# A change to a kernel

A Trainium2 kernel in raw Bass. Each change is traced through the code before it is run; then its result is given, and at the end why.

## The inputs

From the reference program:

~~~python
kernel_name = 'mk_prb_d1_jaxref_r4_a33c2a'
~~~

The reference program's inputs, by name, type and shape:

~~~text
L0_attn_x: float32 [4, 2048, 256]
L0_attn_wq1: float32 [128, 128]
L0_attn_bq1: float32 [128]
L0_attn_wk1: float32 [128, 128]
L0_attn_bk1: float32 [128]
L0_attn_wv1: float32 [128, 128]
L0_attn_bv1: float32 [128]
L0_attn_wo1: float32 [128, 128]
L0_attn_bo1: float32 [128]
L0_attn_wq2: float32 [128, 128]
L0_attn_bq2: float32 [128]
L0_attn_wk2: float32 [128, 128]
L0_attn_bk2: float32 [128]
L0_attn_wv2: float32 [128, 128]
L0_attn_bv2: float32 [128]
L0_attn_wo2: float32 [128, 128]
L0_attn_bo2: float32 [128]
L0_attn_g1: float32 [128]
L0_attn_be1: float32 [128]
L0_attn_g2: float32 [128]
L0_attn_be2: float32 [128]
L0_attn_w_ff1: float32 [1024, 256]
L0_attn_b_ff1: float32 [1024]
L0_attn_w_ff2: float32 [256, 1024]
L0_attn_b_ff2: float32 [256]
L0_attn_g_ff: float32 [256]
L0_attn_be_ff: float32 [256]
L0_ffn_W1: float32 [256, 1024]
L0_ffn_b1: float32 [1024]
L0_ffn_W2: float32 [1024, 256]
L0_ffn_b2: float32 [256]
~~~

## The kernel

This version passes the check below. Parts that the changes do not touch are left out, as marked.

~~~python
import numpy as np
import concourse.bass as bass
from concourse import mybir
from contextlib import ExitStack, contextmanager
B, S, D = 4, 2048, 256
DH = D // 2
HEADS, DK = 8, 16
FF = 1024
EPS = 1e-5
ALPHA, BETA = 0.1, 0.1
P = 128
TILES = S // P
CHUNK = 512
CHUNKS = S // CHUNK
CT = CHUNK // P
GROUPS = 2
GH = HEADS // GROUPS
ROW = P // GH
HB = FF // P
# ... lines 20 to 25 left out
ROWS = STACK + 2
PARTS = 2
PAIRS = HEADS // 2
HALF = P // 2
HOLT_ROWS = P // 4 + 2 * (CT - 1)
# ... lines 31 to 37 stand in the diff
    _at += _w
N_COLS = _at
ACT_TURN, ACT_HOLT, ACT_VALUES, ACT_BACK = 0, 4, (6, 10), 8
ACT_USES = 12
SAMPLE = 16
MAX_TILES = SLOT // (HEADS * SAMPLE)
MAX_USES = {"sample": TILES * HEADS * SAMPLE // SLOT, "all": HEADS * TILES * 2}
UNITS = GROUPS * CHUNKS
# ... lines 46 to 51 stand in the diff
HALF_TOK = HT * P
HALVES = TILES // HT
X_GROW, Y_GROW, W_GROW = 8.0, 4.0, 64.0
# ... lines 55 to 62 stand in the diff
    def __init__(self, new):
        self.x_in = [new(f"x_in_{cc}") for cc in range(CHUNKS)]
        self.xn_ready = new("xn_ready")
# ... lines 66 to 83 left out
        self.pv_done = new("pv_done")
        self.o_read = new("o_read")
        self.out_made = new("out_made")
        self.out_read = new("out_read")
# ... lines 88 to 101 left out
        self.step = new("dve_steps")
# ... lines 103 to 108 left out
    def settle(self, wait=None):
        (wait or self.eng.wait_ge)(*(() if wait is None else (self.eng,)), self.sem, self.base + self.n)
# ... lines 111 to 167 left out
def build(nc, x, packed, w_ff, w_ffn, out):
    f32, bf16, i32, f32r, f16 = mybir.dt.float32, mybir.dt.bfloat16, mybir.dt.int32, mybir.dt.float32r, mybir.dt.float16
    ALU, ACT, AX = mybir.AluOpType, mybir.ActivationFunctionType, mybir.AxisListType
    ds = bass.ds
    ctx = ExitStack()
    with ctx:
        def sb(name, shape, dt=f32):
            return ctx.enter_context(nc.sbuf_tensor(name, shape, dt))
# ... lines 176 to 182 stand in the diff
        shared_end = nc.sbuf_base
        def c(name):
            return con[:, COLS[name][0]:COLS[name][1]]
# ... lines 186 to 188 left out
        bv = c("bv")
        wo = c("wo").rearrange("p (a g n) -> p a g n", a=2, g=GROUPS)
# ... lines 191 to 194 left out
        carry_state = c("carry_state")[0:2, :]
# ... lines 196 to 206 left out
        def hold(eng, semaphore, value):
            eng.wait_ge(semaphore, value)
            eng.sem_inc(held, 1)
# ... lines 210 to 223 left out
        def fast_programs():
            xn = sb("xn", [P, TILES, D])
            resid = sb("resid", [P, TILES, D])
            xt_parts = sb("xt_parts", [P, 2, 2, S], f16)
            v_sb = sb("v_sb", [P, 2, TILES, HEADS, DK + 1])
            p_sb = sb("p_sb", [P, 4, SLOT])
            k_st = sb("k_st", [P, PAIRS, S], f16)
# ... lines 231 to 238 stand in the diff
            hid_one = sb("hid_one", [P, HALF_TOK])
            second = sb("second", [P, 2, HT, D])
            area = sb("area", [P, 4 * SLOT])
            k_diag = sb("k_diag", [P, HEADS, SAMPLE], f16)
# ... lines 243 to 270 left out
            p_half = p_sb[:, :, :].rearrange("p i n -> p (i n)").bitcast(f16)
            k_parts = p_half[:, 0:PARTS * S].rearrange("p (i s) -> p i s", i=PARTS)
# ... lines 273 to 278 stand in the diff
            USES, SAVES = joint.uses, joint.act_saves
            assert opening.uses == USES and USES % 4 == 0 and MAX_USES["sample"] == 2 and opening.act_saves == SAVES
# ... lines 281 to 298 left out
            stack_in = [sem(f"stack_in_{g}") for g in range(GROUPS)]
# ... lines 300 to 308 left out
            pv_done = sem("pv_done")
            o_read = sem("o_read")
            att_ready = sem("att_ready")
            out_made = sem("out_made")
            out_read = sem("out_read")
# ... lines 314 to 316 left out
            net2_made = sem("net2_made")
            net2_read = sem("net2_read")
# ... lines 319 to 349 left out
            def fill(eng, a, pairs, stack, parts, which, landed):
                n = pairs.stop - pairs.start
                rows_ = slice(2 * DK * pairs.start, 2 * DK * pairs.stop)
                for half in range(2):
                    for r, part in enumerate(parts):
                        src = part_dram[a, which, part, rows_, :].rearrange("(n h d) s -> h d n s", h=2, d=DK)[half]
                        at = HALF * half + DK * r
                        eng.dma_start(stack[at:at + DK, pairs, :], src).then_inc(landed, 16)
# ... lines 358 to 363 left out
            def sync_program(sp):
# ... lines 365 to 449 left out
                sp.wait_ge(second_out, 16 * (HALVES * B + 2))
                sp.wait_ge(stored, 16 * (CHUNKS * B + 2))
            def pool_program(pool):
# ... lines 453 to 461 left out
                def residual(b):
                    hold(pool, work_read, b * USES + joint.back + 2 + 4)
                    pool.wait_ge(ff_read, CHUNKS * b + 2)
                    pool.tensor_tensor(resid[:, :, :], xn[:, :, :], rows("bo", TILES), ALU.add).then_inc(xn_used, 1)
# ... lines 466 to 472 stand in the diff
                def first_y(b, cc):
                    n = CHUNKS * b + cc
                    y4 = resid[:, CT * cc:CT * (cc + 1), :]
                    pool.wait_ge(y_normal, n + 1)
                    pool.tensor_tensor(y4, y4, rows("gamma", CT), ALU.mult).then_inc(y_scaled, 1)
                    pool.wait_ge(y_scaled, n + 1)
                    pool.tensor_tensor(y4, y4, rows("beta", CT), ALU.add).then_inc(y_ready, 1)
# ... lines 480 to 505 left out
                for a in range(2):
                    pool.memset(v_sb[:, a, :, :, DK:DK + 1], 1.0).then_inc(v_ones_made, 1)
                pool.wait_ge(consts_in, 16)
                pool.tensor_scalar(b1_grown[:, :], c("b1"), X_GROW * W_GROW, None, ALU.mult).then_inc(bias_grown, 1)
                pool.tensor_scalar(bf_grown[:, :], c("b_ff1"), Y_GROW * W_GROW, None, ALU.mult).then_inc(bias_grown, 1)
                pool.wait_ge(ones_out, 16 * HEADS)
                batches_in_line(pool, first, middle, last)
            def scalar_program(act):
                def prologue(b, before=None):
# ... lines 515 to 540 left out
                    def values(a):
                        for i in range(2):
                            copy(order.v[a] + i, v_sb[:, a, 8 * i:8 * (i + 1), :, 0:DK],
                                 lambda flat: flat.rearrange("p (t h n) -> p t h n", t=8, n=DK)).then_inc(act_saved, 1)
# ... lines 545 to 580 left out
                def attention(b):
                    for n in range(UNITS2 * STEPS):
                        act.wait_ge(scores_made, UNITS2 * STEPS * b + n + 1)
                        if n % 2 == 0:
                            act.wait_ge(pv_done, UNITS2 * TILES * b + n // 2 + 1)
# ... lines 586 to 589 left out
                def nets(b, ahead=0):
                    for cc in range(CHUNKS):
                        n = CHUNKS * b + cc
                        act.wait_ge(net_done, n + 1)
                        for m in range(HB):
                            bank = slot[m // 2 % 2][:, (m % 2) * CHUNK:(m % 2 + 1) * CHUNK]
                            act.wait_ge(hid_made, HB * n + m + 1)
                            act.wait_ge(hid_ready, HB * n + m + 1)
# ... lines 598 to 618 left out
            def vector_program(dve):
                step = Steps(dve, dve_steps)
                def rsqrt(n):
                    v, r, t = rs[:, 0, 0:n], rs[:, 1, 0:n], rs[:, 2, 0:n]
                    step(dve.tensor_scalar(v, mv[:, 0:n, 1], EPS, None, ALU.add))
                    step.settle()
                    step(dve.tensor_scalar(t.bitcast(i32), v.bitcast(i32), 1, None, ALU.logical_shift_right))
                    step.settle()
                    step(dve.tensor_scalar(r.bitcast(i32), t.bitcast(i32), -1.0, float(0x5F3759DF), ALU.mult, ALU.add))
                    for _ in range(NEWTON):
                        step.settle()
                        step(dve.tensor_tensor(t, r, r, ALU.mult))
                        step.settle()
                        step(dve.scalar_tensor_tensor(t, t, -0.5, v, ALU.mult, ALU.mult))
                        step.settle()
                        step(dve.scalar_tensor_tensor(r, t, 1.5, r, ALU.add, ALU.mult))
                    step.settle()
# ... lines 636 to 650 left out
                def first_state(b):
                    dve.memset(state[0:2, 0, :], 0.0).then_inc(xn_ready, 1)
                    dve.wait_ge(xn_ready, b + 2)
                    dve.tensor_copy(state[0:1, 0, :], xn[0:1, 0, 0:DH]).then_inc(state_saved, 1)
                def first_layer_norm():
# ... lines 656 to 665 left out
                    dve.scalar_tensor_tensor(shift[:, half:], mv[:, half:, 0], -1.0, rs[:, 1, half:], ALU.mult, ALU.mult).then_inc(shift_made, 1)
# ... lines 667 to 673 left out
                    dve.wait_ge(x_in[q], 16 * (b + 1))
                    normalise([xn[:, t, :] for t in range(CT * q, CT * (q + 1))])
                    dve.sem_inc(normed, 1)
# ... lines 677 to 712 stand in the diff
                    n = HB * (HALVES * b + i) + k
                    bank = side[:, (k % 2) * HALF_TOK:(k % 2 + 1) * HALF_TOK]
                    dve.wait_ge(hid2_made, n + 1)
                    dve.tensor_scalar(hid_one[:, :], bank, b1_grown[:, k:k + 1], 0.0, ALU.add, ALU.max).then_inc(hid2_read, 1)
                    dve.wait_ge(hid2_read, n + 1)
                    step(dve.tensor_copy(hid_hi[:, k, :], hid_one[:, :]))
                    step.settle()
                    dve.tensor_tensor(hid_lo[:, k, :], hid_one[:, :], hid_hi[:, k, :], ALU.subtract).then_inc(hid2_ready, 1)
                    hold(dve, hid2_ready, n + 1)
                def second_tile(b, i, t):
                    n = HT * (HALVES * b + i) + t
                    tile = second[:, i % 2, t, :]
                    dve.wait_ge(second_in[i % 2], 16 * (HALVES // 2 * b + i // 2 + 1))
                    dve.wait_ge(net2_made, n + 1)
                    dve.scalar_tensor_tensor(tile, side[:, t * D:(t + 1) * D], 1.0 / (X_GROW * W_GROW * W_GROW), tile, ALU.mult, ALU.add)\
                        .then_inc(net2_read, 1)
                    dve.wait_ge(net2_read, n + 1)
                    dve.tensor_tensor(tile, tile, c("b2"), ALU.add).then_inc(second_ready, 1)
# ... lines 731 to 737 stand in the diff
                    dve.sem_inc(y_normal, 1)
                def first_y(b, cc):
                    y_stats(b, cc)
                    rsqrt(2 * CT)
                    y_normalised(b, cc)
                def low_y(b, cc, bank):
                    n = CHUNKS * b + cc
                    dve.wait_ge(yt_rounded, n + 1)
                    dve.scalar_tensor_tensor(yt_lo, bank[:, :], Y_GROW, yt_hi, ALU.mult, ALU.subtract).then_inc(yt_saved, 1)
                def finish(b, cc, halves=1):
# ... lines 748 to 752 left out
                    for h in range(halves):
# ... lines 754 to 760 left out
                        dve.scalar_tensor_tensor(o_part, slot[2 + cc % 2][:, :].rearrange("p (t n) -> p t n", t=CT)[:, tiles, :],
                                                 1.0 / (Y_GROW * W_GROW * W_GROW), resid[:, CT * cc:CT * (cc + 1), :][:, tiles, :],
                                                 ALU.mult, ALU.add).then_inc(ff_read if last_part else ff_half_read, 1)
# ... lines 764 to 773 left out
                        dve.tensor_tensor(o_part, o_part, x4[:, tiles, :], ALU.add).then_inc(o_ready if last_part else o_half_ready, 1)
                        if last_part:
                            dve.wait_ge(o_ready, n + 2)
                def prologue(b, before=None):
# ... lines 778 to 814 left out
                    def split(a, which, i):
# ... lines 816 to 819 left out
                        dve.scalar_tensor_tensor(parts[:, 1, lo:hi], slot[use % 4][:, :], bqk[:, 2 * a + which:2 * a + which + 1],
                                                 parts[:, 0, lo:hi], ALU.add, ALU.subtract).then_inc(parts_ready, 1)
                        dve.wait_ge(parts_ready, n)
                        dve.sem_inc(work_read, 1)
                    def sample_keys():
                        dve.tensor_tensor(k_diag[:, :, :], k_parts[:, 0:1, 0:S:S // SAMPLE].broadcast_to([P, HEADS, SAMPLE]),
                                          c("own").rearrange("p (h n) -> p h n", n=1).broadcast_to([P, HEADS, SAMPLE]),
                                          ALU.mult).then_inc(diag_ready, 1)
# ... lines 828 to 830 left out
                    def maxima(a):
                        for i in range(2):
                            made(order.max[a] + i)
                            dve.tensor_reduce(negmax[:, :, MAX_TILES * i:MAX_TILES * (i + 1)].rearrange("p h t -> p t h"),
                                              slot[(order.max[a] + i) % 4][:, :].rearrange("p (t h k) -> p t h k", h=HEADS, k=SAMPLE),
                                              AX.X, ALU.max, negate=True).then_inc(work_read, 1)
                    def turn(a):
# ... lines 838 to 841 left out
                        step(dve.tensor_scalar(negmax_t[:, 0, :], src, GROW ** -2, None, ALU.mult))
                        step.settle()
                        dve.scalar_tensor_tensor(negmax_t[:, 1, :], src, GROW ** -2, negmax_t[:, 0, :], ALU.mult, ALU.subtract)\
                            .then_inc(negmax_parts, 1)
# ... lines 846 to 852 stand in the diff
                        next_state(2)
                        attended(before, UNITS2 - 1)
# ... lines 855 to 869 left out
                    if before is None:
# ... lines 871 to 877 left out
                        dve.scalar_tensor_tensor(w_parts[:, 1], w_raw, W_GROW, w_parts[:, 0], ALU.mult, ALU.subtract).then_inc(w_split, 1)
# ... lines 879 to 897 left out
                    turn(1)
                    dve.sem_inc(work_read, 1)
# ... lines 900 to 906 stand in the diff
                        step(dve.tensor_scalar(part, part, limit ** 2, None, ALU.is_le))
                        step.settle()
                        step(dve.tensor_reduce(fine[:, col:col + 1], part, AX.X, ALU.min))
                        step.settle()
                def attention(b, next_norm):
                    for n in range(UNITS2):
                        i = n // 2
                        if n > 0:
                            evict(b, n - 1)
# ... lines 916 to 922 stand in the diff
                                invert(1)
                            hidden_half(b, i, 2)
                            if n > 0:
                                attended(b, n - 1)
                            hidden_half(b, i, 3)
# ... lines 928 to 953 stand in the diff
                                    first_state(b + 1)
                            if not next_norm and n == 1:
# ... lines 956 to 974 left out
                    nets(b)
                def last(b):
# ... lines 977 to 983 stand in the diff
                    check_sums(b, UNITS2 - 1)
                    add_projection(b, UNITS2 - 1)
                    first_y(b, CHUNKS - 1)
                    for cc in range(CHUNKS):
                        if cc + 1 < CHUNKS:
                            low_y(b, cc + 1, slot[2 + (cc + 1) % 2])
                        if cc + 1 == CHUNKS:
                            dve.tensor_reduce(all_fine[:, :], fine[:, :], AX.X, ALU.min).then_inc(added, 1)
                        finish(b, cc, 1 if cc + 1 < CHUNKS else 2)
                dve.sem_inc(work_read, 4)
                dve.sem_inc(o_read, 1)
# ... lines 995 to 1000 left out
                dve.tensor_scalar(c("wqk"), c("wqk"), GROW, None, ALU.mult).then_inc(grown, 1)
                dve.tensor_scalar(c("bqk"), c("bqk"), GROW, None, ALU.mult).then_inc(grown, 1)
                dve.wait_ge(grown, 2)
                dve.tensor_tensor(c("b2"), c("b2"), c("beta_ff"), ALU.add).then_inc(added, 1)
# ... lines 1005 to 1007 left out
                dve.scalar_tensor_tensor(wf_parts[:, 1], wf_raw, W_GROW, wf_parts[:, 0], ALU.mult, ALU.subtract).then_inc(wf_split, 1)
# ... lines 1009 to 1013 left out
                dve.tensor_reduce(least[:, :], slot[0][0:1, 0:P], AX.X, ALU.min).then_inc(added, 1)
                dve.wait_ge(second_out, 16 * (HALVES * B + 2))
                dve.wait_ge(stored, 16 * (CHUNKS * B + 2))
                dve.wait_ge(added, 3)
                dve.tensor_scalar(again[:, :], least[:, :], 0.5, None, ALU.is_lt).then_inc(flagged, 1)
            def tensor_program(pe):
                def narrow(out, lhs, rhs, start, stop):
                    for r in range(P // ROW):
                        mm = pe.matmul(out[ROW * r:ROW * (r + 1), :], lhs[:, ROW * r:ROW * (r + 1)], rhs, start=start, stop=stop,
# ... lines 1023 to 1044 stand in the diff
                        pe.wait_ge(net2_read, HT * h)
                    bank = side[:, (k % 2) * HALF_TOK:(k % 2 + 1) * HALF_TOK]
                    tok = slice(HALF_TOK * i, HALF_TOK * (i + 1))
                    for n, (w, src) in enumerate(((w1_hi, xt_hi), (w1_hi, xt_lo), (w1_lo, xt_hi))):
                        for f in range(2):
                            mm = narrow(bank, w[:, f, k * P:(k + 1) * P], src[:, f, tok], n + f == 0, n == 2 and f == 1)
                    mm.then_inc(hid2_made, 1)
                def second_out_part(b, i, k):
                    h = HALVES * b + i
# ... lines 1054 to 1061 stand in the diff
                        for n, (src, w) in enumerate(((hid_hi, w2_hi), (hid_hi, w2_lo), (hid_lo, w2_hi))):
                            mm = narrow(side[:, t * D:(t + 1) * D], src[:, m, t * P:(t + 1) * P], w[:, m, :],
                                        m == 0 and n == 0, m == HB - 1 and n == 2)
                    if first == HB - 2:
# ... lines 1066 to 1071 left out
                def prologue(b, before=None):
# ... lines 1073 to 1158 left out
                        pass
                    if before is not None:
                        pe.wait_ge(work_read, w0 + 4)
# ... lines 1162 to 1168 stand in the diff
                    project(0, 1)
                    values(0)
                    maxima(0)
# ... lines 1172 to 1183 left out
                        transpose_y(before, 0, slot[order.y % 4]).then_inc(work_made, 1)
                    for i in range(2):
                        transpose8(order.back + i, lambda t: xt[1][:, (8 * i + t) * P:(8 * i + t + 1) * P])
# ... lines 1187 to 1193 stand in the diff
                            elif g == 0:
                                hold(pe, k_first_in, 16 * K_LOADS * (b + 1))
# ... lines 1196 to 1199 left out
                        for n in (2 * kt, 2 * kt + 1):
                            at = STEPS * unit + n
                            pe.wait_ge(exp_done, UNITS2 * STEPS * b + at - 2 + 3)
                            if at == 2:
                                pe.wait_ge(ff_read, CHUNKS * b + 1)
                            for k in range(2):
                                pair, rows_ = GH // 2 * g + n % 2, slice(HALF * k, HALF * k + ROWS)
                                mm = pe.matmul(slot[at % 3][:, k * CHUNK:(k + 1) * CHUNK], k_st[rows_, pair, kt * P:(kt + 1) * P],
# ... lines 1208 to 1214 stand in the diff
                            if kt + 1 < TILES:
                                scores(unit, kt + 1)
                            elif unit + 1 < UNITS2:
# ... lines 1218 to 1224 stand in the diff
                                if unit == 0:
                                    pe.wait_ge(ff_read, CHUNKS * b + 2)
                            pe.wait_ge(exp_done, STEPS * u + 2 * kt + 2 + 3)
                            for j in range(GH):
# ... lines 1229 to 1232 left out
                            mm.then_inc(pv_done, 1)
# ... lines 1234 to 1243 left out
                def nets(b, following=None):
                    for cc in range(CHUNKS):
# ... lines 1246 to 1248 left out
                        for m in range(HB):
# ... lines 1250 to 1255 left out
                            pe.wait_ge(hid_read, HB * n + m + 1)
# ... lines 1257 to 1261 left out
                        if following is None and cc == 0:
                            out_projection(b, UNITS2 - 1)
                        for t in range(CT):
                            if t == CT - 1 and cc + 1 < CHUNKS:
# ... lines 1266 to 1272 stand in the diff
                                    pe.wait_ge(hid_ready, HB * n + m + 1 + 2)
                                for r, (src, w) in enumerate(((h_hi, wf2_hi), (h_hi, wf2_lo), (h_lo, wf2_hi))):
                                    mm = pe.matmul(bank[:, t * D:(t + 1) * D], src[:, m, t * P:(t + 1) * P], w[:, m, :],
                                                   start=(m == 0 and r == 0), stop=(m == HB - 1 and r == 2))
# ... lines 1277 to 1294 left out
                pe.sem_inc(pv_done, 2)
# ... lines 1296 to 1301 left out
        def general_programs():
# ... lines 1303 to 1311 left out
            att = xt
# ... lines 1313 to 1351 left out
            o_bank = [slot[3][:, i * CHUNK:(i + 1) * CHUNK] for i in range(2)]
# ... lines 1353 to 1363 left out
            def sync_program(sp):
# ... lines 1365 to 1383 left out
                def attended(b):
                    hold(sp, s.pv_done, 2 * UNITS * TILES * (b + 1) + 2)
# ... lines 1386 to 1404 left out
                sp.dma_start(ones_dram, q_st[0:2, 0:GH, :].bitcast(f32)).then_inc(ones_out, 16)
# ... lines 1406 to 1408 left out
                sp.wait_ge(s.second_out, 16 * CHUNKS * B)
                sp.wait_ge(s.stored, 16 * (CHUNKS * B + 1))
            def pool_program(pool):
# ... lines 1412 to 1418 left out
                def fill(a, g, stack, parts, which):
                    pairs = slice(GH // 2 * g, GH // 2 * (g + 1))
                    for half in range(2):
                        for r, part in enumerate(parts):
# ... lines 1423 to 1425 left out
                            pool.dma_start(raw(stack[at:at + DK, pairs, :]), src).then_inc(s.stack_in[g], 16)
# ... lines 1427 to 1446 left out
                def residual(b):
                    hold(pool, s.work_read, b * order.uses + order.branch[0]["back"] + 2 + 4)
                    pool.wait_ge(s.y_ready, CHUNKS * b + 1)
                    pool.tensor_tensor(resid[:, :, :], xn[:, :, :], rows("bo", TILES), ALU.add).then_inc(s.xn_used, 1)
# ... lines 1451 to 1467 left out
                pool.memset(q_st[0:2, 0:GH, :].bitcast(f32), GROW * GROW).then_inc(ones_made, 1)
                for a in range(2):
                    pool.memset(v_sb[:, a, :, :, DK:DK + 1], 1.0).then_inc(v_rest_made, 1)
                    pool.memset(v_sb[:, a, :, :, DK + 1:], 0.0).then_inc(v_rest_made, 1)
                pool.wait_ge(ones_out, 16)
                batches(pool, prologue, middle, last)
            def scalar_program(act):
# ... lines 1475 to 1500 left out
                def activate(b, cc, which):
# ... lines 1502 to 1504 left out
                    for m in range(HB):
                        act.wait_ge(s.hid_made, HB * n + m + 1)
                        act.activation(hidden[:, m, :], slot[m // 2 % 2][:, (m % 2) * CHUNK:(m % 2 + 1) * CHUNK], ACT.Relu,
                                       bias=bias[:, m:m + 1]).then_inc(s.hid_read, 1)
                def attention(b):
                    for n in range(2 * UNITS * STEPS):
                        act.wait_ge(s.scores_made, 2 * UNITS * STEPS * b + n + 1)
                        if n % 2 == 0:
                            act.wait_ge(s.pv_done, 2 * UNITS * TILES * b + n // 2 + 1)
# ... lines 1514 to 1536 left out
            def vector_program(dve):
                step = Steps(dve, s.step)
                def rsqrt(n):
                    v, r, t = rs[:, 0, 0:n], rs[:, 1, 0:n], rs[:, 2, 0:n]
                    step(dve.tensor_scalar(v, mv[:, 0:n, 1], EPS, None, ALU.add))
                    step.settle()
                    step(dve.tensor_scalar(t.bitcast(i32), v.bitcast(i32), 1, None, ALU.logical_shift_right))
                    step.settle()
                    step(dve.tensor_scalar(r.bitcast(i32), t.bitcast(i32), -1.0, float(0x5F3759DF), ALU.mult, ALU.add))
                    for _ in range(NEWTON):
                        step.settle()
                        step(dve.tensor_tensor(t, r, r, ALU.mult))
                        step.settle()
                        step(dve.scalar_tensor_tensor(t, t, -0.5, v, ALU.mult, ALU.mult))
                        step.settle()
                        step(dve.scalar_tensor_tensor(r, t, 1.5, r, ALU.add, ALU.mult))
                    step.settle()
# ... lines 1554 to 1568 left out
                def layer_norm(b):
# ... lines 1570 to 1573 left out
                    dve.tensor_copy(state[0:1, 0, :], xn[0:1, 0, 0:DH]).then_inc(s.state_saved, 1)
                def prologue(b, before=None):
# ... lines 1576 to 1597 left out
                    dve.wait_ge(s.o_read, 2 * UNITS * b + 2)
                    for a in range(2):
# ... lines 1600 to 1604 left out
                        def split(which, parts, first, halves=range(2)):
                            for i in halves:
                                lo, hi = i * SLOT, (i + 1) * SLOT
                                dve.wait_ge(s.first_part, 4 * br + 2 * which + i + 1)
                                dve.scalar_tensor_tensor(parts[:, 1, lo:hi], slot[(first + i) % 4][:, :], bqk[:, 2 * a + which:2 * a + which + 1],
                                                         raw(parts[:, 0, lo:hi]), ALU.add, ALU.subtract).then_inc(s.parts_ready, 1)
# ... lines 1611 to 1634 left out
                                dve.tensor_scalar(k_all[:, i, :], raw(k_parts[:, i, :]), c("own")[:, h:h + 1], None, ALU.mult)\
# ... lines 1636 to 1653 left out
                def attention(b, next_norm):
                    dve.wait_ge(s.second_out, 16 * CHUNKS * (b + 1))
                    den, rden = scratch[:, 0:CHUNK], scratch[:, CHUNK:]
# ... lines 1657 to 1682 left out
                def first_y(b, cc, y4=y4):
# ... lines 1684 to 1689 left out
                    dve.tensor_tensor(y4, y4, rows("beta", CT), ALU.add).then_inc(s.y_ready, 1)
                    dve.wait_ge(s.y_ready, n + 2)
                def finish(b, cc, number, y4=y4, bank=slot[2]):
# ... lines 1693 to 1695 left out
                    dve.tensor_tensor(o4, bank[:, :].rearrange("p (t n) -> p t n", t=CT), y4, ALU.add).then_inc(s.ff_read, 1)
# ... lines 1697 to 1704 left out
                    dve.tensor_tensor(o4, o4, x4, ALU.add).then_inc(s.o_ready, 1)
# ... lines 1706 to 1738 left out
                dve.sem_inc(s.o_read, 2)
                for semaphore in (s.second_ready, s.y_ready, s.ff_read, s.o_ready, s.out_read):
# ... lines 1741 to 1746 left out
            def tensor_program(pe):
                def prologue(b, before=None):
# ... lines 1749 to 1762 left out
                    for j in range(4):
# ... lines 1764 to 1766 left out
                        if j == 3:
                            pe.wait_ge(s.out_read, 2 * CHUNKS * b + 1)
# ... lines 1769 to 1834 left out
                def net_hidden(number, w1, src):
                    for m in range(HB):
                        pe.wait_ge(s.hid_read, HB * number + m + 1)
# ... lines 1838 to 1841 left out
                def net_out(number, sl, w2, between=None):
                    for t in range(CT):
                        if t == CT - 1 and between:
                            between()
                        for m in range(HB):
                            if t == 0:
                                pe.wait_ge(s.hid_read, HB * number + m + 1 + 4)
# ... lines 1849 to 1869 left out
                def slots_free(b):
                    pe.wait_ge(s.hid_read, HB * CHUNKS * (2 * b + 1) + 4)
                    pe.wait_ge(s.ff_read, CHUNKS * b + 1)
                    pe.wait_ge(s.second_ready, CHUNKS * (b + 1) + 1)
                def out_projection(b, a, i):
                    if i == 0:
                        pe.wait_ge(s.o_read, UNITS * (2 * b + a + 1) + 2)
                    pe.wait_ge(s.out_read, CHUNKS * (2 * b + a) + i + (1 if a == 0 else 0))
# ... lines 1878 to 1883 left out
                    mm.then_inc(s.out_made, 1)
                def attention(b):
                    def scores(unit, kt):
                        a, g, c_ = UNIT_LIST[unit]
                        if kt == 0 and c_ == 0:
                            hold(pe, s.stack_in[g], 16 * LOADS_WIDE * (2 * b + a + 1))
                        for n in (2 * kt, 2 * kt + 1):
                            at = STEPS * unit + n
                            pe.wait_ge(s.exp_done, 2 * UNITS * STEPS * b + at - 2 + 3)
                            for k in range(2):
                                pair, rows_ = GH // 2 * g + n % 2, slice(HALF * k, HALF * k + ROWS)
# ... lines 1895 to 1898 left out
                    for unit, (a, g, c_) in enumerate(UNIT_LIST):
                        u = 2 * UNITS * b + unit
                        for kt in range(TILES):
# ... lines 1902 to 1905 left out
                            if kt == 0:
                                pe.wait_ge(s.o_read, u + 1)
                                if unit == UNITS + 1:
                                    pe.wait_ge(s.out_read, CHUNKS * (2 * b + 1) + 1)
                            pe.wait_ge(s.exp_done, STEPS * u + 2 * kt + 2 + 3)
# ... lines 1911 to 1915 left out
                            mm.then_inc(s.pv_done, 1)
# ... lines 1917 to 1934 left out
                def last(b):
# ... lines 1936 to 1941 left out
                    pe.wait_ge(s.out_read, 2 * CHUNKS * B + 1)
# ... lines 1943 to 1946 left out
                pe.sem_inc(s.pv_done, 2)
# ... lines 1948 to 1994 left out
def kernel(**inputs):
# ... lines 1996 to 2000 left out
    def put(name, a):
        lo, hi = COLS[name]
        packed[:a.shape[0], lo:hi] = a.reshape(a.shape[0], hi - lo)
# ... lines 2004 to 2007 left out
    bv = np.zeros((GH, ROW, 2, GROUPS), np.float32)
    wo = np.zeros((GH, ROW, 2, GROUPS, DH), np.float32)
# ... lines 2010 to 2019 left out
    put("beta_ff", by_partition(get("be_ff")))
    put("b_ff2", by_partition(get("b_ff2")))
    put("b2", by_partition(v["L0_ffn_b2"]))
# ... lines 2023 to 2028 stand in the diff
    def net(w1, w2):
        return np.concatenate([w1.reshape(2, P, FF).transpose(1, 0, 2).reshape(P, -1),
                               w2.reshape(HB, P, D).transpose(1, 0, 2).reshape(P, -1)], 1)
# ... lines 2032 to 2042 left out
~~~

## The check

Each version is built for the chip and then run in the instruction-level simulator with its race detector on. The run must end, and the outputs must be finite and agree with the reference within bounds. A version can fail by a data race, a semaphore race, a deadlock, NaN or inf, wrong values, a read of memory that it has not written, or a refusal by the build. The simulator fills memory that was never written with NaN and refuses most reads of bytes that still belong to an earlier tile.

## Change 1, to the kernel above

~~~diff
--- before.py
+++ after.py
@@ -31,7 +31,8 @@
 _WIDTHS = [("wqk", 4 * P), ("bqk", 4), ("wv", 2 * DH), ("bv", 2 * GROUPS), ("wo", 2 * GROUPS * P),
            ("bo", 2 * DH), ("gamma", D), ("beta", D), ("gamma_ff", D), ("beta_ff", D), ("b_ff2", D), ("b2", D),
            ("b_ff1", HB), ("b1", HB), ("ident", P), ("holt", CHUNK), ("holt_state", 2 * CT), ("carry", CHUNK),
-           ("carry_state", 2), ("own", HEADS), ("holt_local", CT * HOLT_ROWS)]
+           ("carry_state", 2), ("own", HEADS), ("holt_local", CT * HOLT_ROWS),
+           ("wo_pair", 2 * DH), ("bv_pair", 2), ("own_rows", 2)]
 COLS, _at = {}, 0
 for _name, _w in _WIDTHS:
     COLS[_name] = (_at, _at + _w)
@@ -46,6 +47,8 @@
 UNITS2 = 2 * UNITS
 STEPS = 2 * TILES
 UNIT_LIST = [(a, g, c) for a in range(2) for g in range(GROUPS) for c in range(CHUNKS)]
+PAIRED_UNITS = [(a, g, c) for a in range(2) for c in range(CHUNKS) for g in range(GROUPS)]
+CHUNKS2 = 2 * CHUNKS
 K_LOADS, Q_LOADS = 2 * len(K_PART), 2 * (len(Q_PART) + 1)
 LOADS_WIDE = 2 * (len(K_PART) * 2 + 2)
 HT = 2
@@ -55,8 +58,8 @@
 WF1_LIMIT, BF_LIMIT, GAMMA_LIMIT, BETA_LIMIT = 0.2 * W_GROW, 5.0, 2.5, 1.5
 B1_LIMIT, W1_LIMIT, W2_LIMIT = 10.0, 0.45 * W_GROW, 900.0 * W_GROW
 NET_KTS, FIRST_NET_KTS, PROJECTION_KT = [0, 2, 4, 6, 10, 12, 14, 15], [6, 8, 10, 11, 12, 13, 14, 15], 8
-NORM_UNITS, Y_UNITS = [5, 7, 9, 11], {13: 0, 15: 2}
-O_ROWS = list(range(DK + 1)) + [DK] * (ROW - DK - 1)
+NORM_UNITS, Y_UNITS = [3, 5, 7, 9], {11: 0, 13: 1, 15: 2}
+O_ROWS = [list(range(DK + 1)) + [DK] * (ROW - DK - 1), [DK] * DK + list(range(DK))]
 NEWTON = 3
 RSQRT_STEPS = 3 + 3 * NEWTON
 class Semaphores:
@@ -176,7 +179,7 @@
         def dram(name, shape, dt):
             return nc.dram_tensor(name, shape, dt, kind="Internal").ap()
         con = sb("con", [P, N_COLS])
-        fine = sb("fine", [P, B * UNITS2 + 8])
+        fine = sb("fine", [P, B * CHUNKS2 + 8])
         all_fine = sb("all_fine", [P, 1])
         least = sb("least", [1, 1])
         again = sb("again", [1, 1], i32)
@@ -231,8 +234,8 @@
             q_st = sb("q_st", [P, PAIRS, S], f16)
             wf_parts = sb("wf_parts", [P, 2, 4 * SLOT], f16)
             w_parts = sb("w_parts", [P, 2, 4 * SLOT], f16)
-            att = sb("att", [P, 2, CHUNK])
-            o_sb = sb("o_sb", [P, CHUNK])
+            att = sb("att", [P, CHUNK])
+            o_sb = sb("o_sb", [P, 2, CHUNK])
             den = sb("den", [P, CHUNK])
             rden = sb("rden", [P, CHUNK])
             hid_parts = sb("hid_parts", [P, 2, HB, HALF_TOK], f16)
@@ -273,6 +276,8 @@
             q_parts = p_half[:, PARTS * S:2 * PARTS * S].rearrange("p (i s) -> p i s", i=PARTS)
             h_hi, h_lo = (p_half[:, i * HB * CHUNK:(i + 1) * HB * CHUNK].rearrange("p (m n) -> p m n", m=HB) for i in range(2))
             o_bank, side = slot[3][:, 0:CHUNK], slot[3][:, CHUNK:]
+            wo_pair = c("wo_pair").rearrange("p (a n) -> p a n", a=2)
+            bv_pair, own_rows = c("bv_pair"), c("own_rows")
             holt_local = c("holt_local").rearrange("p (t n) -> p t n", t=CT)
             holt_carry = con[0:HOLT_ROWS, COLS["carry"][0]:COLS["carry"][1]]
             opening, joint = FastOrder(True), FastOrder(False)
@@ -466,7 +471,7 @@
                 def refill(b):
                     spilled(2 * b + 1)
                     for g in range(GROUPS):
-                        hold(pool, pv_done, TILES * (UNITS2 * b + CHUNKS * (g + 1)) + 2)
+                        hold(pool, pv_done, TILES * (UNITS2 * b + UNITS - 1 + g) + 2)
                         fill(pool, 1, GROUP_PAIRS[g], k_st, K_PART, 0, stack_in[g])
                         fill(pool, 1, GROUP_PAIRS[g], q_st, Q_PART, 1, stack_in[g])
                         fill_max(pool, 1, GROUP_PAIRS[g], stack_in[g])
@@ -677,36 +682,42 @@
                 def evict(b, n):
                     u = UNITS2 * b + n
                     hold(dve, pv_done, TILES * (u + 1) + 2)
-                    dve.stream_shuffle(o_sb[:, :], o_bank, O_ROWS).then_inc(o_read, 1)
+                    dve.stream_shuffle(o_sb[:, n % 2, :], o_bank, O_ROWS[n % 2]).then_inc(o_read, 1)
                     hold(dve, o_read, u + 2)
-                def denominators():
-                    step(dve.stream_shuffle(den[:, :], o_sb[:, :], [DK] * 32))
+                def first_sums():
+                    step(dve.stream_shuffle(den[:, :], o_sb[:, 0, :], [DK] * ROW))
+                    step.settle()
+                    step(dve.tensor_scalar(den[:, :], den[:, :], own_rows[:, 0:1], None, ALU.mult))
+                    step.settle()
+                def second_sums():
+                    step(dve.stream_shuffle(rden[:, :], o_sb[:, 1, :], [0] * ROW))
+                    step.settle()
+                    step(dve.scalar_tensor_tensor(den[:, :], rden[:, :], own_rows[:, 1:2], den[:, :], ALU.mult, ALU.add))
                     step.settle()
                 def invert(half):
                     cols = slice(half * HALF_TOK, (half + 1) * HALF_TOK)
                     step(dve.reciprocal(rden[:, cols], den[:, cols]))
                     step.settle()
                 def attended(b, n):
-                    a, g, c_ = UNIT_LIST[n]
-                    step(dve.tensor_tensor(att[:, n % 2, :], o_sb[:, :], rden[:, :], ALU.mult))
-                    step.settle()
-                    dve.tensor_scalar(att[:, n % 2, :], att[:, n % 2, :], bv[:, GROUPS * a + g:GROUPS * a + g + 1], None, ALU.add)\
+                    a, g, c_ = PAIRED_UNITS[n]
+                    for i in range(2):
+                        step(dve.scalar_tensor_tensor(o_sb[:, i, :], o_sb[:, i, :], own_rows[:, i:i + 1], rden[:, :], ALU.mult, ALU.mult))
+                    step.settle()
+                    dve.scalar_tensor_tensor(att[:, :], o_sb[:, 0, :], bv_pair[:, a:a + 1], o_sb[:, 1, :], ALU.add, ALU.add)\
                         .then_inc(att_ready, 1)
                 def check_sums(b, n):
                     step(dve.tensor_scalar(den[:, :], den[:, :], SUM_LIMIT, None, ALU.is_le))
                     step.settle()
                     step(dve.scalar_tensor_tensor(den[:, :], rden[:, :], SUM_LIMIT, den[:, :], ALU.is_le, ALU.mult))
                     step.settle()
-                    step(dve.tensor_reduce(fine[:, ds(UNITS2 * b + n, 1)], den[:, :], AX.X, ALU.min))
+                    step(dve.tensor_reduce(fine[:, ds(CHUNKS2 * b + n // 2, 1)], den[:, :], AX.X, ALU.min))
                     step.settle()
                 def add_projection(b, n):
-                    a, g, c_ = UNIT_LIST[n]
-                    u = UNITS2 * b + n
-                    if n == 0:
+                    a, g, c_ = PAIRED_UNITS[n]
+                    m = CHUNKS2 * b + n // 2
+                    if n == 1:
                         dve.wait_ge(xn_used, b + 1)
-                    if g == 1:
-                        dve.wait_ge(out_read, u)
-                    dve.wait_ge(out_made, u + 1)
+                    dve.wait_ge(out_made, m + 1)
                     part = resid[:, CT * c_:CT * (c_ + 1), a * DH:(a + 1) * DH]
                     dve.tensor_tensor(part, side.rearrange("p (t n) -> p t n", t=CT), part, ALU.add).then_inc(out_read, 1)
                 def hidden_half(b, i, k):
@@ -731,7 +742,7 @@
                 def y_halves(cc):
                     return [resid[:, CT * cc + t, a * DH:(a + 1) * DH] for t in range(CT) for a in range(2)]
                 def y_stats(b, cc):
-                    dve.wait_ge(out_read, UNITS2 * b + UNITS2 - CHUNKS + cc + 1)
+                    dve.wait_ge(out_read, CHUNKS2 * b + CHUNKS + cc + 1)
                     statistics(y_halves(cc))
                 def y_normalised(b, cc):
                     apply(y_halves(cc))
@@ -846,7 +857,7 @@
                         dve.wait_ge(negmax_parts, 2 * b + a + 1)
                     if before is not None:
                         evict(before, UNITS2 - 1)
-                        denominators()
+                        second_sums()
                         invert(0)
                         local_states()
                         invert(1)
@@ -900,7 +911,7 @@
                 def weights_fine(tests):
                     flat = area[:, 0:2 * FF]
                     for i, tile, limit in tests:
-                        col = B * UNITS2 + i
+                        col = B * CHUNKS2 + i
                         part = flat[:, 0:tile.shape[-1]]
                         step(dve.tensor_tensor(part, tile, tile, ALU.mult))
                         step.settle()
@@ -916,7 +927,7 @@
                         if n % 2 == 0:
                             hidden_half(b, i, 0)
                             if n > 0:
-                                denominators()
+                                second_sums()
                                 invert(0)
                             hidden_half(b, i, 1)
                             if n > 0:
@@ -928,26 +939,13 @@
                             if n > 0:
                                 add_projection(b, n - 1)
                             hidden_half(b, i, 4)
-                            if n == UNITS2 - 2:
-                                y_stats(b, 1)
-                            elif n > 0:
+                            if n > 0:
                                 check_sums(b, n - 1)
-                            hidden_half(b, i, 5)
-                            if n == UNITS2 - 2:
-                                rsqrt(2 * CT)
-                                y_normalised(b, 1)
-                            hidden_half(b, i, 6)
-                            if n == UNITS2 - 2:
-                                check_sums(b, n - 1)
-                            hidden_half(b, i, 7)
+                            for k in range(5, HB):
+                                hidden_half(b, i, k)
                         else:
-                            denominators()
-                            invert(0)
-                            invert(1)
-                            attended(b, n - 1)
-                            check_sums(b, n - 1)
+                            first_sums()
                             second_tile(b, i, 0)
-                            add_projection(b, n - 1)
                             if next_norm and n in NORM_UNITS:
                                 layer_norm(b + 1, NORM_UNITS.index(n))
                                 if n == NORM_UNITS[-1]:
@@ -977,7 +975,7 @@
                     attention(b, False)
                     evict(b, UNITS2 - 1)
                     low_y(b, 0, slot[2])
-                    denominators()
+                    second_sums()
                     invert(0)
                     invert(1)
                     attended(b, UNITS2 - 1)
@@ -1023,22 +1021,20 @@
                                        skip_group_check=True)
                     return mm
                 def out_projection(b, n):
-                    a, g, c_ = UNIT_LIST[n]
-                    u, i = UNITS2 * b + n, (n + 1) // 2
-                    pe.wait_ge(att_ready, u + 1)
+                    a, g, c_ = PAIRED_UNITS[n]
+                    m, i = CHUNKS2 * b + n // 2, (n + 1) // 2
+                    pe.wait_ge(att_ready, m + 1)
                     if n == UNITS2 - 1:
                         pe.wait_ge(net2_read, HT * HALVES * (b + 1))
-                    elif n % 2:
+                    else:
                         pe.wait_ge(hid2_read, HB * (HALVES * b + i) + 4)
-                    else:
-                        pe.wait_ge(net2_read, HT * (HALVES * b + i) + 1)
                     for t in range(CT):
-                        mm = narrow(side[:, t * P:(t + 1) * P], att[:, n % 2, t * P:(t + 1) * P], wo[:, a, g, :], True, True)
+                        mm = narrow(side[:, t * P:(t + 1) * P], att[:, t * P:(t + 1) * P], wo_pair[:, a, :], True, True)
                     mm.then_inc(out_made, 1)
                 def second_hidden(b, i, k):
                     h = HALVES * b + i
                     if k == 4 and i > 0:
-                        pe.wait_ge(out_read, UNITS2 * b + 2 * i)
+                        pe.wait_ge(out_read, CHUNKS2 * b + i)
                     elif k > 0:
                         pe.wait_ge(hid2_read, HB * h + k)
                     elif i > 0:
@@ -1054,8 +1050,6 @@
                     t, first = k // 4, 2 * (k % 4)
                     if k == 0:
                         pe.wait_ge(hid2_read, HB * (h + 1))
-                    if k == 4:
-                        pe.wait_ge(out_read, UNITS2 * b + 2 * i + 1)
                     for m in (first, first + 1):
                         if t == 0:
                             pe.wait_ge(hid2_ready, HB * h + m + 1)
@@ -1162,7 +1156,7 @@
                         smoothing(nothing)
                         out_projection(before, UNITS2 - 1)
                         carried(3)
-                        pe.wait_ge(out_read, UNITS2 * b)
+                        pe.wait_ge(out_read, CHUNKS2 * b)
                     turned()
                     saved_turn()
                     project(0, 0)
@@ -1187,7 +1181,7 @@
                     maxima(1)
                 def attention(b):
                     def scores(unit, kt):
-                        a, g, c_ = UNIT_LIST[unit]
+                        a, g, c_ = PAIRED_UNITS[unit]
                         if kt == 0 and c_ == 0:
                             if a == 1:
                                 hold(pe, stack_in[g], 16 * (K_LOADS + Q_LOADS) * (b + 1))
@@ -1208,7 +1202,7 @@
                                                q_st[rows_, pair, c_ * CHUNK:(c_ + 1) * CHUNK], start=True, stop=True)
                             mm.then_inc(scores_made, 1)
                     scores(0, 0)
-                    for unit, (a, g, c_) in enumerate(UNIT_LIST):
+                    for unit, (a, g, c_) in enumerate(PAIRED_UNITS):
                         u = UNITS2 * b + unit
                         net_kts = FIRST_NET_KTS if unit == 0 else NET_KTS
                         for kt in range(TILES):
@@ -1218,7 +1212,7 @@
                                 scores(unit + 1, 0)
                             if kt in net_kts:
                                 (second_out_part if unit % 2 else second_hidden)(b, unit // 2, net_kts.index(kt))
-                            if kt == PROJECTION_KT and unit > 0:
+                            if kt == PROJECTION_KT and unit > 0 and unit % 2 == 0:
                                 out_projection(b, unit - 1)
                             if kt == 0:
                                 pe.wait_ge(o_read, u + 1)
@@ -1266,7 +1260,7 @@
                                 if following is not None and cc == 0:
                                     pe.wait_ge(work_read, (following + 1) * USES + 4)
                                 if following is None and cc == 0:
-                                    pe.wait_ge(out_read, UNITS2 * (b + 1))
+                                    pe.wait_ge(out_read, CHUNKS2 * (b + 1))
                                 transpose_y(b, cc + 1, slot[2 + (cc + 1) % 2]).then_inc(yt_made, 1)
                             for m in range(HB):
                                 if t == 0:
@@ -2023,6 +2017,17 @@
     put("b_ff1", get("b_ff1").reshape(HB, P).T)
     put("b1", v["L0_ffn_b1"].reshape(HB, P).T)
     put("ident", np.eye(P, dtype=np.float32))
+    bv_pair = np.zeros((GH, ROW, 2), np.float32)
+    wo_pair = np.zeros((GH, ROW, 2, DH), np.float32)
+    own_rows = np.zeros((GH, ROW, 2), np.float32)
+    for g in range(GROUPS):
+        rows_ = slice(DK * g, DK * (g + 1))
+        bv_pair[:, rows_] = bv[:, :DK, :, g]
+        wo_pair[:, rows_] = wo[:, :DK, :, g]
+        own_rows[:, rows_, g] = 1
+    put("wo_pair", wo_pair.reshape(P, -1))
+    put("bv_pair", bv_pair.reshape(P, -1))
+    put("own_rows", own_rows.reshape(P, -1))
     put("own", np.repeat(np.eye(HEADS, dtype=np.float32), DK, 0))
     for name, table in zip(("holt", "holt_state", "carry", "carry_state", "holt_local"), smoothing_tables()):
         put(name, table)
~~~

### Trace

1. Hunks in order.
 - Column table: `wo_pair`, `bv_pair`, `own_rows` add 256+2+2 columns to `con`.
 - `PAIRED_UNITS` (a, c, g) and `CHUNKS2` = 8 are added.
 - `NORM_UNITS`, `Y_UNITS` and `O_ROWS` (two 32-entry masks) change.
 - `fine` goes from 72 to 40 columns. `att` loses its second buffer and `o_sb` gains one.
 - Views of the new constants are added.
 - `refill`: new `pv_done` thresholds.
 - DVE helpers: `evict`, `first_sums`, `second_sums`, `attended`, `check_sums`, `add_projection` work on pairs; `out_read`, `out_made`, `att_ready` now count once a pair.
 - `y_stats` and `weights_fine` take the new counts; the DVE prologue calls `second_sums`.
 - DVE `attention`: the odd unit loses its projection, and the chunk-1 normalisation leaves unit 14.
 - PE: `out_projection`, `second_hidden`, `second_out_part`, the prologue, `scores`, the unit loop and `nets` take new waits; the `k == 4` wait of `second_out_part` is deleted.
 - Host: the three constants are filled.

2. Constants and row layout. `ROW` = 128/4 = 32. `O_ROWS[0]` is 17+15 = 32 entries and `O_ROWS[1]` is 16+16 = 32. Unit parity equals g in `PAIRED_UNITS`. An even unit puts its values in rows 0-15 and its sum in row 16; an odd unit puts its sum in rows 0-15 and its values in rows 16-31. `first_sums` broadcasts row 16 (`[DK] * ROW`) and masks with `own_rows[:, 0:1]`. `second_sums` broadcasts row 0 of `o_sb[:, 1, :]`, which is a sum, and adds it masked by column 1. The host fills `own_rows[:, rows_, g] = 1` for rows 16g to 16g+15, so all 32 rows get a denominator. `wo_pair` and `bv_pair` use the same rows. The arithmetic agrees.

3. Is the DVE chain settled? `attended` issues two independent in-place products, then `step.settle()`, then `(o_sb0 + bv_pair) + o_sb1`. Each dependent pair in `first_sums` and `second_sums` has a settle between. The pointer scalars are [P, 1] SBUF columns, legal for VectorE. `den` set at odd n is next used at even n+1; the printed lines between write no `den`. This holds on what is printed.

4. Does one `att` suffice? At unit 2, `attended(b, 1)` raises `att_ready` to 8b+1. PE waits `m + 1` = 8b+1, projects, and raises `out_made`. `add_projection(b, 1)` waits `out_made` 8b+1 in the same unit. The next `attended` is at unit 4, after that wait, so the old reads are over. The same wait also puts the last read of `o_sb` before the next `evict`: PE waited on `att_ready`, which the reading instruction raised.

5. Counts of `out_read`. Unit 2i runs `add_projection(b, 2i-1)`, with m = 8b+i-1, giving `out_read` = 8b+i. `second_hidden` at `k == 4` waits `CHUNKS2 * b + i`: for i=1, 8b+1; for i=7, 8b+7. The last pair (n=15) makes 8(b+1), matching the prologue's `CHUNKS2 * b` for the batch before and `nets`' `CHUNKS2 * (b + 1)`. `y_stats` of chunk cc waits 8b+4+cc+1, reached at even unit 10+2cc; `Y_UNITS` places chunks 0, 1, 2 at units 11, 13, 15. No wait here exceeds its supply.

6. `out_projection` at an even unit: `PROJECTION_KT` = 8 lies between kt 6 (k=3) and kt 10 (k=4). It waits `hid2_read` at `HB * (HALVES * b + i) + 4`, so the four earlier hidden reads of `side` are done. DVE puts `attended` before `hidden_half(b, i, 3)` and `add_projection` after it, so there is no cycle. k=4 then waits for the DVE read through `out_read`.

7. `refill`: group 0 of a=0 ends with unit 6, and `UNITS - 1 + g` = 7 finished units. Group 1 ends with unit 7, giving 8. `scores` for a=1 starts at units 8 and 9 with c=0 and holds on `stack_in[g]`. The loads are neither early nor impossible.

8. `xn`: `layer_norm(b + 1, 0)` now runs at unit 3. `add_projection(b, 1)` at unit 2 waits `xn_used` b+1 first, so the residual has read `xn`. The order of the sync engine's loads is left out. Space: `con` grows 1040 bytes, `fine` shrinks 128, `att` and `o_sb` cancel; that is 912 bytes a partition, with no total available.

9. The deleted wait. `side = slot[3][:, CHUNK:]` is 512 fp32, exactly one 2 KiB bank. In odd unit 2i+1, `second_out_part` uses t = `k // 4`: k=0..3 write `side[:, 0:256]`, k=4..7 write `side[:, 256:512]`. DVE's `second_tile(b, i, 0)` waits `net2_made` and reads `side[:, 0:256]`. What now orders that read before PE's k=4 write? The removed line was `pe.wait_ge(out_read, UNITS2 * b + 2 * i + 1)`. That increment came from DVE's `add_projection(b, n - 1)`, which stood after `second_tile(b, i, 0)`, itself containing a wait on `net2_read`. The old odd-unit projection also waited `net2_read` at `HT * (HALVES * b + i) + 1`. Both are gone.

10. Is there another path? In unit 1 with i=0, NET_KTS puts k=3 at kt 6 and k=4 at kt 10. k=3 completes tile 0. Between them PE waits in `scores` on `exp_done`, raised by ScalarE, and before the value matmuls on `exp_done` again. ScalarE's loop waits on `scores_made` and `pv_done`, both from PE. `o_read` is waited at kt 0 only, and `evict` precedes `second_tile`. `out_projection` is skipped for odd units. Inside `second_out_part`, the `hid2_ready` wait is under `if t == 0`, so t=1 has no wait at all. No path comes back from DVE's tile-0 read. DVE also waits there on `second_in`, a DMA, so the read may be late by any amount.

11. Do disjoint columns excuse it? The bytes differ, but the bank and all four quadrants are the same. The Trainium skill's PSUM page says a TensorE write and a VectorE read in one bank and quadrant at once raise `PSUM_COLLISION`, also with disjoint columns, and that guarding must go by bank and quadrant. The kernel itself guards so elsewhere: `second_hidden` with k > 0 (except `k == 4` with i > 0, which waits on `out_read`) waits `HB * h + k`, the read of the other half, though it writes different columns. The missing order recurs for i = 0..7 in every batch; units 3, 5 and 15 show the same pair.

12. The next unit is safe: `second_hidden` at k=0, i>0 waits `net2_read` at `HT * h`. The hazard is only tile 0's read against tile 1's writes.

13. Weighing: layout, counts, `att` reuse and refill agree. The one fault is the unordered same-bank pair on `side`, first met in unit 1 of batch 0 and unordered on every schedule, though physical overlap depends on timing. A checker that compares only bytes would let it by. The forecast is a data race in the form of a PSUM bank conflict.

Verdict before the run: it fails with a data race (chance of passing: 24 in 100).

### Result

The version failed with a data race.

~~~text
PsumBankConflict: PSUM bank conflict (core 0): PE WRITE(slot3) and the earlier DVE READ(slot3) both use PSUM bank 7, partitions 0-31, and nothing orders them: the earlier instruction is DVE instruction #115 and engine PE is only synchronized with DVE instructions through #112.
Prior Instruction I-12186 : DVE TensorScalarPtr wait:S[net2_made]>=1 out=[dt.float32@second_set:[[1024, 128], [1, 256]]] in=[dt.float32@slot3_set+512:[[1024, 128], [1, 256]], 0.000030517578125, dt.float32@second_set:[[1024, 128], [1, 256]]] op0=AluOpType.mult reverse0=False op1=AluOpType.add reverse1=False apply_transpose=False is_tensor_scalar_addr=False is_scalar_tensor_tensor=True is_tensor_tensor_scan=False negate_second_output=False  update:S[net2_read]++1
Current Instruction I-22894 :  PE Matmult out=[dt.float32@slot3_set+768:[[1024, 32], [1, 256]]] in=[dt.float16@w_parts_set+2048:[[8192, 128], [1, 256]], dt.float16@hid_parts_set+128:[[4096, 128], [1, 32]]] start_tensor_calc=True stop_tensor_calc=False tile_size=(128, 32) tile_position=(0, 0) 
~~~

## Trying a fix

Step 9 found it: DVE #115 is `second_tile` reading `slot3_set+512`, and the PE write at `+768` is `second_out_part` with k=4. The deleted `out_read` wait ordered them; `net2_read` at `HT * h + 1` must replace it.

~~~diff
--- before.py
+++ after.py
@@ -1051,4 +1051,6 @@
                     if k == 0:
                         pe.wait_ge(hid2_read, HB * (h + 1))
+                    if k == 4:
+                        pe.wait_ge(net2_read, HT * h + 1)
                     for m in (first, first + 1):
                         if t == 0:
~~~

The read of tile 0 itself raises `net2_read` to `HT * h + 1`, so the first tile 1 write follows it in every odd unit and batch. DVE needs only k=3's `net2_made`, the earlier unit's values and a DMA, so no cycle appears. No space is added. What remains is a second fault in left-out lines, such as the loads behind the earlier `NORM_UNITS` or an `out_read` count not shown. Chance of passing: 82 in 100.

The patched version passed the check.

The pass confirms that waiting for `net2_read` at `HT * h + 1` cures the fault in the simulator; the patched version was not run on a chip. The wait is met by the read itself, so it gives the order that the bank needs; PE's later instructions stand behind it too. It keeps the pairing whole. The pass showed no second fault behind the first, and the printed code shows no other place to mend.

## Why change 1 failed

Before the change two waits protected these lines: the one on `out_read` at `k == 4`, and the odd-unit projection's on `net2_read`. The deciding rule is in the Trainium skill's PSUM page: a TensorE write and a VectorE read in one bank and quadrant must be ordered, disjoint columns included.

On a chip, that page measured errors and wrong read data when such accesses overlap, so results can be wrong; whether these two overlap in time was not run.

The trace in hindsight. The forecast before the first run was right, and for the reported cause, which steps 9 to 11 name. Step 1 is wrong in a detail that decides nothing: the diff adds no wait to `second_out_part`, `scores` or the unit loop; it takes one from the first and gives the other two `PAIRED_UNITS`.

Step 10 rested partly on left-out lines of `scores` and of ScalarE's attention; the message's statement of how far PE is synchronized with DVE settles that no other path ordered the pair. The patched version's pass settles, for the simulator, that the space counted in step 8 fits and that the counts of steps 5 to 7 hold.

To carry over. When a removed producer takes a semaphore wait with it, list every access that wait also ordered, and for PSUM compare by bank and quadrant, since accesses of two engines to one bank and quadrant need an order even where their columns differ.
